# A change to a kernel

A Trainium2 kernel in raw Bass. Each change is traced through the code before it is run; then its result is given, and at the end why.

## The inputs

From the reference program:

~~~python
kernel_name = 'mk_vit_tower_cls_d4_tok_img256_r4_ffa447'
~~~

The reference program's inputs, by name, type and shape:

~~~text
x: float32 [2, 64, 128, 64]
cls_tok: float32 [1, 1, 64]
L0_tok_W: float32 [64, 1152]
L0_attn_x_mix: float32 [6, 64]
L0_attn_W_r: float32 [64, 64]
L0_attn_W_k: float32 [64, 64]
L0_attn_W_v: float32 [64, 64]
L0_attn_W_o: float32 [64, 64]
L0_attn_A_w: float32 [64, 64]
L0_attn_B_w: float32 [64, 64]
L0_attn_b_w: float32 [64]
L0_attn_A_a: float32 [64, 64]
L0_attn_B_a: float32 [64, 64]
L0_attn_b_a: float32 [64]
L0_attn_A_g: float32 [64, 128]
L0_attn_B_g: float32 [128, 64]
L0_attn_k_k: float32 [64]
L0_attn_k_a: float32 [64]
L0_attn_r_k: float32 [64]
L0_attn_gn_w: float32 [64]
L0_attn_gn_b: float32 [64]
L0_ffn_attention_mask: float32 [8, 1, 1, 1024]
L0_ffn_wr: float32 [64, 1]
L0_ffn_br: float32 [1]
L0_ffn_w1: float32 [64, 256]
L0_ffn_b1: float32 [256]
L0_ffn_w2: float32 [256, 64]
L0_ffn_b2: float32 [64]
L1_attn_Wq: float32 [64, 64]
L1_attn_bq: float32 [64]
L1_attn_Wk: float32 [64, 64]
L1_attn_bk: float32 [64]
L1_attn_Wv: float32 [64, 64]
L1_attn_bv: float32 [64]
L1_ffn_ln1_w: float32 [64]
L1_ffn_ln2_w: float32 [64]
L1_ffn_wq: float32 [64, 64]
L1_ffn_wk: float32 [32, 64]
L1_ffn_wv: float32 [32, 64]
L1_ffn_wo: float32 [64, 64]
L1_ffn_router_w: float32 [8, 64]
L1_ffn_w1: float32 [8, 170, 64]
L1_ffn_w2: float32 [8, 64, 170]
L1_ffn_w3: float32 [8, 170, 64]
L2_attn_w_qkv: float32 [192, 64]
L2_attn_w_proj: float32 [64, 64]
L2_attn_qn_w: float32 [2]
L2_attn_kn_w: float32 [2]
L2_ffn_router_w: float32 [32, 64]
L2_ffn_router_b: float32 [32]
L2_ffn_W1: float32 [32, 64, 16]
L2_ffn_b1: float32 [32, 16]
L2_ffn_W2: float32 [32, 16, 64]
L2_ffn_b2: float32 [32, 64]
L3_attn_wq: float32 [512, 65]
L3_attn_wv: float32 [512, 65]
L3_attn_wk: float32 [8, 64]
L3_attn_fanout_w: float32 [64, 65]
L3_attn_a2a: int32 [255]
L3_ffn_gate_w: float32 [64, 8]
L3_ffn_gate_b: float32 [8]
L3_ffn_w1: float32 [8, 64, 256]
L3_ffn_b1: float32 [8, 256]
L3_ffn_w2: float32 [8, 256, 64]
L3_ffn_b2: float32 [8, 64]
~~~

## The kernel

This version passes the check below. Parts that the changes do not touch are left out, as marked.

~~~python
from contextlib import ExitStack
import numpy as np
import concourse.bass as bass
from concourse import mybir
ALU = mybir.AluOpType
ACT = mybir.ActivationFunctionType
F32 = mybir.dt.float32
I32 = mybir.dt.int32
BF16 = mybir.dt.bfloat16
AX = mybir.AxisListType
B = 2
D = 64
SEQ = 1025
P = 114
NT = 9
T = B * NT
PADSEQ = P * NT
COLS = B * PADSEQ
GRP = 3 * P
NG = T // 3
LAST = P - 2
# ... lines 22 to 27 stand in the diff
    def __call__(self, ins):
        self.n += 1
        ins.then_inc(self.sem, 1)
        self.eng.wait_ge(self.sem, self.n)
def constants():
    c = {}
    ident = np.eye(128, dtype=np.float32)
    c["c_ident"] = ident
    c["c_ident2"] = np.concatenate([np.eye(64), np.eye(64)]).astype(np.float32)
    dft = np.zeros((128, 9, 16), np.float64)
    for slot in range(18):
        f, imag = slot % 9, slot // 9
        ang = 2 * np.pi * f * np.arange(16) / 16
        row = (-np.sin(ang) if imag else np.cos(ang)) / 4.0
        dft[(slot % 2) * 64:(slot % 2) * 64 + 64, slot // 2, :] = row
    c["c_dft"] = dft.astype(np.float32)
    s = np.arange(P)[:, None]
    t = np.arange(P)[None, :]
    mid = (s <= MID).astype(np.float64)
    rel = np.stack([(s <= t) - mid, (s < t) - mid], 1)
    c["c_rel"] = rel.astype(np.float32)
# ... lines 49 to 54 left out
    c["c_sub"] = -lev[0].T.astype(np.float32)
    c["c_before"] = (t < s).astype(np.float32)
    rm = np.ones((P, 1), np.float32)
    rm[P - 1] = 0.0
    c["c_rowmask"] = rm
    blk = np.arange(128)
    c["c_block16"] = ((blk[:, None] // 16) == (blk[None, :] // 16)).astype(np.float32)
    inv = 1.0 / 10000.0 ** (np.arange(0, 16, 2, dtype=np.float32) / 16)
    freqs = np.outer(np.arange(PADSEQ, dtype=np.float32), inv)
    cos, sin = np.cos(freqs), np.sin(freqs)
    rope = np.stack([np.concatenate([cos, cos], 1), np.concatenate([-sin, sin], 1)], 1)
    c["c_rope"] = np.ascontiguousarray(rope.reshape(NT, P, 2, 16).transpose(1, 2, 0, 3)).astype(np.float32)
    c["c_negmask"] = np.where(t > s, np.float32(-1e30), np.float32(0))
    e = np.arange(8)
    c["c_before8"] = np.tile((e[None, :] < e[:, None]).astype(np.float32).reshape(1, 8, 8), (P, 1, 1))
    c["c_causal"] = (t >= s).astype(np.float32)
    for n in (8, 32):
        c[f"c_eye{n}"] = np.eye(n, dtype=np.float32)
        c[f"c_first{n}"] = np.tile(np.arange(n, 0, -1, dtype=np.float32)[None, :], (P, 1))
    c["c_token"] = np.ascontiguousarray(np.arange(PADSEQ, dtype=np.float32).reshape(NT, P).T)
# ... lines 75 to 86 stand in the diff
    c["c_expand"] = ex
    return c
def bc(ap, n):
    return ap.unsqueeze(1).to_broadcast([ap.shape[0], n, ap.shape[1]])
def bcl(ap, w):
    return ap.unsqueeze(2).to_broadcast([ap.shape[0], ap.shape[1], w])
class Core:
    def __init__(self, nc, A, ctx):
        self.nc, self.A, self.ctx = nc, A, ctx
        self.ps = ctx.enter_context(nc.psum_tensor("ps", [128, 8, 512], F32))
        self.h = self.sb("h", [P, T, D])
# ... lines 98 to 100 left out
    def sb(self, name, shape, dt=F32, ctx=None):
        return (ctx or self.ctx).enter_context(self.nc.sbuf_tensor(name, shape, dt))
    def sem(self, name):
        self.sems.append(self.nc.alloc_semaphore(name=name))
        return self.sems[-1]
# ... lines 106 to 108 left out
            def _(pool):
                self.nc.clear_and_free_semaphores(self.sems)
# ... lines 111 to 123 left out
        ins = nc.tensor.transpose(K.ps[:, u // 3, (u % 3) * P:(u % 3 + 1) * P],
                                  x[:, 2 * u:2 * u + 2, :].rearrange("p a b -> p (a b)"), K.ident[0:P, 0:P])
        if u % 3 == 2:
            ins.then_inc(done, 1)
def layernorm_dve(nc, dve, link, x, out, tmp, st, var_ready, std_ready, eps=1e-5):
# ... lines 129 to 141 left out
def stage_embed(nc, K, A):
    with ExitStack() as ctx:
        sb = lambda n, s: K.sb("em_" + n, s, ctx=ctx)
        sem = lambda n: K.sem("em_" + n)
        W = sb("W", [64, 1152])
# ... lines 147 to 158 left out
        ps = K.ps
# ... lines 160 to 193 left out
            def _(act):
                act.wait_ge(wt_ps, 1)
                nc.scalar.copy(WT[:, 0:8, :].rearrange("p a b -> p (a b)"), ps[:, 0, :]).then_inc(wt_sb, 1)
                nc.scalar.copy(WT[:, 8, :], ps[:, 1, 0:64]).then_inc(wt_sb, 1)
                act.wait_ge(f_ps, 1)
                nc.scalar.copy(F[:], ps[:, 2, :]).then_inc(f_sb, 1)
                act.wait_ge(wc_ps, 1)
                nc.scalar.copy(Wc[:].rearrange("p (h j) o -> p j h o", h=2),
                               ps[:, 3, :].rearrange("p (j h o) -> p j h o", j=4, h=2)).then_inc(wc_sb, 1)
# ... lines 203 to 243 left out
        sb = lambda n, s: K.sb("rw_" + n, s, ctx=outer)
# ... lines 245 to 257 left out
def rwkv_projections(nc, K, A, TM):
    with ExitStack() as ctx:
        sb = lambda n, s: K.sb("rp_" + n, s, ctx=ctx)
        sem = lambda n: K.sem("rp_" + n)
        ps, ident = K.ps, K.ident
# ... lines 263 to 265 left out
        S = sb("S", [128, 2, PADSEQ + 1])
# ... lines 267 to 272 left out
        w_in, mix_in, z_ok, wmix = sem("w_in"), sem("mix_in"), sem("zeros"), sem("wmix")
        chain, var_ready, std_ready, x_ready, x_twice = (sem("chain"), sem("var"), sem("std"), sem("x"), sem("x_twice"))
# ... lines 275 to 281 left out
            def _(sp):
                for half in range(2):
                    rows = slice(64 * half, 64 * half + 64)
                    for _, name, c, n in order:
                        sp.dma_start(WA[rows, c:c + n], A["L0_attn_" + name]).then_inc(w_in, 16)
                    with nc.allow_non_contiguous_dma(reason="six columns"):
                        sp.dma_start(mix[rows, :], A["L0_attn_x_mix"].rearrange("i d -> d i")).then_inc(mix_in, 16)
                sp.wait_ge(z_ok, 1)
                sp.dma_start(BB[0:64, 0:64], A["L0_attn_B_w"]).then_inc(w_in, 16)
                sp.dma_start(BB[64:128, 64:128], A["L0_attn_B_a"]).then_inc(w_in, 16)
                sp.dma_start(BG[:], A["L0_attn_B_g"]).then_inc(w_in, 16)
            @block.gpsimd
            def _(pool):
                nc.gpsimd.memset(BB[:], 0.0).then_inc(z_ok, 1)
                pool.wait_ge(z_ok, 1)
                nc.gpsimd.memset(S[64:128, :, 0:1], 0.0).then_inc(z_ok, 1)
                pool.wait_ge(z_ok, 2)
                pool.wait_ge(x_ready, 1)
                nc.gpsimd.tensor_copy(x2[:, :, 64:128], x2[:, :, 0:64]).then_inc(x_twice, 1)
# ... lines 301 to 371 left out
def rwkv_scaled(nc, K, A, TM, QT, Bt, Kt, Y, bonus, F):
    with ExitStack() as ctx:
        sb = lambda n, s: K.sb("rs_" + n, s, ctx=ctx)
        sem = lambda n: K.sem("rs_" + n)
        ps, ident = K.ps, K.ident
# ... lines 377 to 379 left out
        kk = sb("kk", [P, T, 64])
# ... lines 381 to 390 left out
        c_in, chain, achain = sem("c_in"), sem("chain"), sem("achain")
        biased, gated, nsq, nroot, logw_ok, cum_ps = (sem("biased"), sem("gated"), sem("nsq"), sem("nroot"),
                                                      sem("logw"), sem("cum_ps"))
        e_ok, scaled, tr_ps, tr_act, tr_dve, lm_ps = (sem("exps"), sem("scaled"), sem("tr_ps"), sem("tr_act"),
# ... lines 395 to 397 left out
        with nc.Block() as block:
            @block.sync
            def _(sp):
                for i, n in enumerate(("b_w", "b_a", "k_k", "k_a", "r_k")):
                    sp.dma_start(rows[:, i, :], row(A["L0_attn_" + n], P)).then_inc(c_in, 16)
                sp.dma_start(rel[:], A["c_rel"]).then_inc(c_in, 16)
                sp.dma_start(sums[:], A["c_sums"]).then_inc(c_in, 16)
            @block.vector
            def _(dve):
# ... lines 407 to 409 left out
                tt(TM[:, :, W_], TM[:, :, W_], bc(rows[:, 0], T), ALU.add).then_inc(biased, 1)
                tt(TM[:, :, A_], TM[:, :, A_], bc(rows[:, 1], T), ALU.add).then_inc(biased, 1)
# ... lines 412 to 427 left out
                tt(KK[:], kk[:], E3[:], ALU.mult).then_inc(scaled, 1)
# ... lines 429 to 478 left out
def rwkv_chunks(nc, K, A, TM, QT, Bt, Kt, Y, F, O):
    with ExitStack() as ctx:
        sb = lambda n, s: K.sb("rc_" + n, s, ctx=ctx)
        ps, ident = K.ps, K.ident
        sem = lambda n: K.sem("rc_" + n)
# ... lines 484 to 490 left out
        c_in, qk_ps, qk_sb, x0, nl_ok = sem("c_in"), sem("qk_ps"), sem("qk_sb"), sem("x0"), sem("nl")
        t1_ps, t1_sb, dx_ps, dx_ok, chain = sem("t1_ps"), sem("t1_sb"), sem("dx_ps"), sem("dx"), sem("chain")
# ... lines 493 to 496 left out
        with nc.Block() as block:
            @block.sync
            def _(sp):
                sp.dma_start(mask4[:], A["c_mask4"]).then_inc(c_in, 16)
                sp.dma_start(lev[:], A["c_levels"]).then_inc(c_in, 16)
                sp.dma_start(sub[:], A["c_sub"]).then_inc(c_in, 16)
# ... lines 503 to 544 left out
            def _(dve):
                link = Chain(dve, chain)
                dve.wait_ge(c_in, 48)
                for t in range(T):
# ... lines 549 to 553 left out
                    nc.vector.tensor_tensor(XX[:, t], XX[:, t], bc(ident[0:P, 0:P], 2), ALU.add).then_inc(x0, 1)
# ... lines 555 to 565 left out
            def _(act):
                for n in range(N):
                    act.wait_ge(t1_ps, n + 1)
                    if n >= GRPS:
                        act.wait_ge(dx_ps, n - GRPS + 1)
                    nc.scalar.copy(flat(T1[:, n % GRPS]), ps[0:P, n % 4, 0:2 * P]).then_inc(t1_sb, 1)
            @block.gpsimd
            def _(pool):
                pool.wait_ge(c_in, 48)
                for k in range(3):
                    s = slice(6 * k, 6 * k + 6)
                    pool.wait_ge(x0, 6 * k + 6)
                    nc.gpsimd.tensor_tensor(NL[:, 0, s], M4[:, s, 0, :], bc(lev[:, 1, :], 6), ALU.mult).then_inc(nl_ok, 1)
                for lvl in range(1, len(LEVELS)):
                    if lvl >= 2:
                        pool.wait_ge(t1_ps, (lvl - 1) * GRPS)
                    nc.gpsimd.tensor_tensor(NL[:, lvl % 2], M4[:, :, 0, :], bc(lev[:, lvl + 1, :], T),
                                            ALU.mult).then_inc(nl_ok, 1)
# ... lines 584 to 676 left out
def rwkv_output(nc, K, A, TM, O, bonus):
    with ExitStack() as ctx:
        sb = lambda n, s: K.sb("ro_" + n, s, ctx=ctx)
        sem = lambda n: K.sem("ro_" + n)
        ps = K.ps
# ... lines 682 to 687 left out
        z_ok = sem("zeros")
        c_in, chain, var_ready, std_ready = sem("c_in"), sem("chain"), sem("var"), sem("std")
# ... lines 690 to 692 left out
            def _(sp):
                sp.dma_start(gn[:, 0, :], row(A["L0_attn_gn_w"], P)).then_inc(c_in, 16)
                sp.dma_start(gn[:, 1, :], row(A["L0_attn_gn_b"], P)).then_inc(c_in, 16)
                sp.wait_ge(z_ok, 1)
                for k in range(2):
                    sp.dma_start(Wo2[64 * k:64 * k + 64, 64 * k:64 * k + 64], A["L0_attn_W_o"]).then_inc(c_in, 16)
            @block.gpsimd
            def _(pool):
                nc.gpsimd.memset(Wo2[:], 0.0).then_inc(z_ok, 1)
# ... lines 702 to 717 left out
            def _(act):
                root_act(nc, act, st[:], var_ready, std_ready)
                for q in range(3):
                    act.wait_ge(tr_ps, q + 1)
                    nc.scalar.copy(OT[:, q], ps[:, q, 0:GRP]).then_inc(tr_sb, 1)
            @block.tensor
            def _(pe):
                pe.wait_ge(o_ok, 1)
                pair_transposes(nc, K, on, tr_ps)
                pe.wait_ge(c_in, 64)
                for q in range(3):
                    pe.wait_ge(tr_sb, q + 1)
                    for k in range(3):
                        ins = nc.tensor.matmul(ps[0:P, 3 + q, 128 * k:128 * k + 128], OT[:, q, k * P:(k + 1) * P],
                                               Wo2[:], start=True, stop=True)
                    ins.then_inc(y_ps, 1)
def stage_depths(nc, K, A):
    KEEP = SEQ // 2 - 1
    with ExitStack() as ctx:
        sb = lambda n, s: K.sb("md_" + n, s, ctx=ctx)
        sem = lambda n: K.sem("md_" + n)
        ps = K.ps
# ... lines 740 to 742 left out
        before = sb("before", [P, P])
# ... lines 744 to 751 left out
        c_in, chain, var_ready, std_ready = sem("c_in"), sem("chain"), sem("var"), sem("std")
# ... lines 753 to 755 left out
        with nc.Block() as block:
            @block.sync
            def _(sp):
                sp.dma_start(wr[:], row(A["L0_ffn_wr"].rearrange("d o -> (d o)"), P)).then_inc(c_in, 16)
                sp.dma_start(br[:], row(A["L0_ffn_br"], P)).then_inc(c_in, 16)
                sp.dma_start(before[:], A["c_before"]).then_inc(c_in, 16)
                sp.dma_start(w1[:], A["L0_ffn_w1"]).then_inc(c_in, 16)
                sp.dma_start(w2[:], A["L0_ffn_w2"].rearrange("(k p) d -> p k d", p=128)).then_inc(c_in, 16)
                with nc.allow_non_contiguous_dma(reason="two columns"):
                    sp.dma_start(b1[:], A["L0_ffn_b1"].rearrange("(k p) -> p k", p=128)).then_inc(c_in, 16)
                sp.dma_start(b2[:], row(A["L0_ffn_b2"], 1)).then_inc(c_in, 16)
# ... lines 767 to 804 left out
            def _(act):
# ... lines 806 to 813 left out
                for n in range(2 * NG):
                    act.wait_ge(hid_ps, n + 1)
                    nc.scalar.activation(HT[:, n % 2, (n // 2) * GRP:(n // 2 + 1) * GRP], ps[:, n % 8, 0:GRP],
                                         ACT.Gelu_apprx_tanh, bias=b1[:, n % 2:n % 2 + 1]).then_inc(hid_sb, 1)
# ... lines 818 to 840 left out
def stage_linear(nc, K, A):
    H = 8
    with ExitStack() as ctx:
        sb = lambda n, s: K.sb("la_" + n, s, ctx=ctx)
        sem = lambda n: K.sem("la_" + n)
        ps = K.ps
# ... lines 847 to 862 left out
        c_in, chain, var_ready, std_ready = sem("c_in"), sem("chain"), sem("var"), sem("std")
# ... lines 864 to 869 left out
        with nc.Block() as block:
# ... lines 871 to 888 left out
            def _(pool):
                nc.gpsimd.memset(XT[64:65, :], 1.0).then_inc(ones_ok, 1)
            @block.vector
            def _(dve):
# ... lines 893 to 912 left out
                tt(blk[:, :, 1], blk[:, :, 1], bc(ps[0:P, 3, 0:128], NT), ALU.subtract).then_inc(kd_ok, 1)
# ... lines 914 to 999 left out
def rms_dve(nc, dve, link, x, out, tmp, st, wrow, var_ready, std_ready, eps=1e-6):
# ... lines 1001 to 1007 left out
def stage_gqa(nc, K, A):
    with ExitStack() as ctx:
        x2 = K.sb("gq_x", [P, T, 64], ctx=ctx)
        W = ExpertWeights(K, ctx)
        gqa_attention(nc, K, A, x2, W)
        moe_top2(nc, K, A, x2, W)
class ExpertWeights:
    NE, FF = 8, 170
    HID = NE * FF
    NCH = -(-HID // 128)
    def __init__(self, K, ctx):
        self.rows = [min(128, self.HID - 128 * c) for c in range(self.NCH)]
        HID, NCH = self.HID, self.NCH
# ... lines 1021 to 1025 left out
    def inputs(self, K, ctx):
        HID, NCH = self.HID, self.NCH
        self.win = K.sb("ew_win", [128, 2, NCH, 128], ctx=ctx)
# ... lines 1029 to 1051 left out
def gqa_prepare(nc, K, A, x2, Q6, QT, KT, V1, WoT, W):
    with ExitStack() as ctx:
        sb = lambda n, s, dt=F32: K.sb("ga_" + n, s, dt, ctx=ctx)
        sem = lambda n: K.sem("ga_" + n)
        ps = K.ps
# ... lines 1057 to 1068 left out
        c_in, chain, var_ready, std_ready = sem("c_in"), sem("chain"), sem("var"), sem("std")
        x_ok, wt_ps, wt_sb, tr_ps, tr_sb = sem("x_ok"), sem("wt_ps"), sem("wt_sb"), sem("tr_ps"), sem("tr_sb")
        qkv_ps, qkv_sb, z_ok, q6_ok, k6_ok, t_ps, t_act, t_dve = (
            sem("qkv_ps"), sem("qkv_sb"), sem("zeros"), sem("q6_ok"), sem("k6_ok"), sem("t_ps"), sem("t_act"),
# ... lines 1073 to 1075 left out
        with nc.Block() as block:
            @block.sync
            def _(sp):
# ... lines 1079 to 1085 left out
                last = 128 * (W.NCH - 1)
                for i, name in enumerate(("w1", "w3")):
                    w = A["L1_ffn_" + name].rearrange("e f d -> (e f) d")
                    for half in range(2):
                        cols = slice(64 * half, 64 * half + 64)
                        sp.dma_start(W.win[:, i, 0:W.NCH - 1, cols],
                                     w[0:last].rearrange("(c p) d -> p c d", p=128)).then_inc(W.in_, 16)
                        sp.dma_start(W.win[0:W.rows[-1], i, W.NCH - 1, cols], w[last:W.HID]).then_inc(W.in_, 16)
# ... lines 1094 to 1097 left out
            def _(pool):
                nc.gpsimd.memset(WT[:], 0.0).then_inc(w_zero, 1)
                pool.wait_ge(w_zero, 1)
                nc.gpsimd.memset(WoT[:], 0.0).then_inc(w_zero, 1)
                pool.wait_ge(w_zero, 2)
                nc.gpsimd.memset(K6[:, :, :, 96:99], 1.0).then_inc(z_ok, 1)
                pool.wait_ge(z_ok, 1)
                nc.gpsimd.memset(Q6[:, :, :, 96:99], 0.0).then_inc(z_ok, 1)
                pool.wait_ge(z_ok, 2)
                nc.gpsimd.memset(V1[:], 1.0).then_inc(z_ok, 1)
            @block.vector
            def _(dve):
# ... lines 1110 to 1121 left out
                tt(xh[:], xh[:], bc(lnw[:], T), ALU.mult).then_inc(x_ok, 1)
# ... lines 1123 to 1196 left out
def gqa_maxima(nc, K, A, Q6, QT, KT, W):
    NH = 4
    with ExitStack() as ctx:
        sb = lambda n, s, dt=F32: K.sb("gm_" + n, s, dt, ctx=ctx)
        sem = lambda n: K.sem("gm_" + n)
        ps = K.ps
# ... lines 1203 to 1208 left out
        c_in, z_ok, chain, s_ps, max_ok, aug_ok, t_ps, t_act, t_dve = (
            sem("c_in"), sem("zeros"), sem("chain"), sem("s_ps"), sem("max_ok"), sem("aug_ok"), sem("t_ps"),
# ... lines 1211 to 1224 left out
            def _(sp):
                sp.dma_start(neg[:], A["c_negmask"]).then_inc(c_in, 16)
# ... lines 1227 to 1336 left out
def gqa_attend(nc, K, A, QT, KT, V1, WoT, x2):
# ... lines 1338 to 1348 left out
    with ExitStack() as ctx:
        sb = lambda n, s, dt=F32: K.sb("gt_" + n, s, dt, ctx=ctx)
        sem = lambda n: K.sem("gt_" + n)
        ps = K.ps
# ... lines 1353 to 1357 left out
        s_ps, exp_ok, mask_ok, av_ps, y_sb, yt_ps, y_ok = (sem("s_ps"), sem("exp_ok"), sem("mask_ok"), sem("av_ps"),
                                                           sem("y_sb"), sem("yt_ps"), sem("y_ok"))
        tr_ps, tr_sb, o_ps, chain = sem("tr_ps"), sem("tr_sb"), sem("o_ps"), sem("chain")
        with nc.Block() as block:
            @block.gpsimd
            def _(pool):
                for n, (b, c, j, hp) in enumerate(units):
                    if j >= 3 * c:
                        pool.wait_ge(exp_ok, n + 1)
                        d = PT[:, n % 4, :, 0:P]
                        nc.gpsimd.affine_select(out=d, in_=d, compare_op=ALU.is_ge, fill=0.0, base=0,
                                                pattern=[[0, 2], [1, P]], channel_multiplier=-1).then_inc(mask_ok, 1)
            @block.vector
            def _(dve):
                link = Chain(dve, chain)
                def normalise(a):
# ... lines 1374 to 1377 left out
                    nc.vector.tensor_tensor(Yt[:, 3 * a:3 * a + 3].rearrange("p t h e -> p (t h) e"), y[:, :, 0:16],
                                            bcl(r, 16), ALU.mult).then_inc(y_ok, 1)
                for a in range(NG):
                    dve.wait_ge(av_ps, last_of[a] + 1)
# ... lines 1382 to 1392 left out
            def _(act):
                for n, (b, c, j, hp) in enumerate(units):
                    w = GRP - max(0, j - 3 * c) * P
                    act.wait_ge(s_ps, n + 1)
                    if n >= 4:
                        act.wait_ge(av_ps, n - 3)
                    b0 = 2 * (n % 2)
                    nc.scalar.activation(PT[:, n % 4, :, 0:w], ps[0:P, b0:b0 + 2, 0:w], ACT.Exp,
                                         scale=0.25).then_inc(exp_ok, 1)
# ... lines 1402 to 1405 left out
            def _(pe):
                def weigh(n):
# ... lines 1408 to 1410 left out
                    pe.wait_ge(exp_ok, n + 1)
# ... lines 1412 to 1419 left out
                    ins.then_inc(av_ps, 1)
# ... lines 1421 to 1428 left out
                for n in range(N + 4):
                    if n < N:
                        b, c, j, hp = units[n]
                        if n >= 2:
                            pe.wait_ge(exp_ok, n - 1)
# ... lines 1434 to 1455 left out
def moe_top2(nc, K, A, x2, W):
    NE, HID, NCH, rows = W.NE, W.HID, W.NCH, W.rows
    KW = 96
    with ExitStack() as ctx:
        sb = lambda n, s, dt=F32: K.sb("mt_" + n, s, dt, ctx=ctx)
        sem = lambda n: K.sem("mt_" + n)
        ps = K.ps
# ... lines 1463 to 1480 left out
        c_in, chain, var_ready, std_ready, pch = (sem("c_in"), sem("chain"), sem("var"), sem("std"),
# ... lines 1482 to 1488 left out
        with nc.Block() as block:
            @block.sync
            def _(sp):
                sp.dma_start(lnw[:], row(A["L1_ffn_ln2_w"], P)).then_inc(c_in, 16)
                sp.dma_start(before8[:], A["c_before8"]).then_inc(c_in, 16)
                sp.dma_start(exf[:], A["c_expand"]).then_inc(c_in, 16)
            @block.gpsimd
            def _(pool):
                link = Chain(pool, pch)
                link(nc.gpsimd.memset(lp[:], 0.0))
                pool.wait_ge(c_in, 48)
                link(nc.gpsimd.tensor_copy(ex[:], exf[:]))
            @block.vector
            def _(dve):
# ... lines 1503 to 1523 left out
                tt(lg[:], ps[0:P, 6, 0:T * NE].rearrange("p (t e) -> p t e", e=NE), bcl(s1[:, 0], NE),
                   ALU.subtract).then_inc(lg_ok, 1)
# ... lines 1526 to 1529 left out
                mine = lg[:].unsqueeze(3).to_broadcast([P, T, NE, NE])
# ... lines 1531 to 1591 left out
            def _(pe):
# ... lines 1593 to 1609 left out
                def down(n):
# ... lines 1611 to 1615 left out
                    half = 64 * (n % 2)
# ... lines 1617 to 1657 left out
def pairs_prepare(nc, K, A, Q12, K12, V1, wpT, QZ):
    with ExitStack() as ctx:
        sb = lambda n, s, dt=F32: K.sb("pp_" + n, s, dt, ctx=ctx)
        sem = lambda n: K.sem("pp_" + n)
        ps = K.ps
# ... lines 1663 to 1679 left out
        c_in, chain, var_ready, std_ready = sem("c_in"), sem("chain"), sem("var"), sem("std")
        x_ok, wt_ps, wt_sb, tr_ps, tr_sb = sem("x_ok"), sem("wt_ps"), sem("wt_sb"), sem("tr_ps"), sem("tr_sb")
        qkv_ps, qkv_sb, z_ok, m_ok, r_ok = sem("qkv_ps"), sem("qkv_sb"), sem("zeros"), sem("m_ok"), sem("r_ok")
        with nc.Block() as block:
            @block.sync
            def _(sp):
                for k in range(2):
                    sp.dma_start(W3[:, :, k], A["L2_attn_w_qkv"].rearrange("(a o) d -> o a d", a=3)).then_inc(c_in, 16)
                sp.dma_start(wp[:], A["L2_attn_w_proj"]).then_inc(c_in, 16)
                sp.dma_start(qkw[:, 0], row(A["L2_attn_qn_w"], P)).then_inc(c_in, 16)
                sp.dma_start(qkw[:, 1], row(A["L2_attn_kn_w"], P)).then_inc(c_in, 16)
            @block.gpsimd
            def _(pool):
                nc.gpsimd.memset(WT[:], 0.0).then_inc(pad_ok, 1)
                pool.wait_ge(pad_ok, 1)
                nc.gpsimd.memset(Q12[:, :, :, 12:32], 0.0).then_inc(z_ok, 1)
                pool.wait_ge(z_ok, 1)
                nc.gpsimd.memset(K12[:, :, :, 12:32], 0.0).then_inc(z_ok, 1)
                pool.wait_ge(z_ok, 2)
                nc.gpsimd.memset(V1[:], 1.0).then_inc(z_ok, 1)
                pool.wait_ge(z_ok, 3)
                nc.gpsimd.memset(QZ[:], 0.0).then_inc(z_ok, 1)
# ... lines 1702 to 1774 left out
def pairs_attend(nc, K, A, Q12, K12, V1, QZ, Y):
# ... lines 1776 to 1795 left out
    RING = 4
    TURNS = {2: ("q", 0), 6: ("q", 1), 10: ("k", 0), 14: ("k", 1)}
    with ExitStack() as ctx:
        sb = lambda n, s, dt=F32: K.sb("pt_" + n, s, dt, ctx=ctx)
        sem = lambda n: K.sem("pt_" + n)
        ps = K.ps
# ... lines 1802 to 1805 left out
        c_in, id_ok, tr_ps, tr_sb = sem("c_in"), sem("id_ok"), sem("tr_ps"), sem("tr_sb")
        s_ps, exp_ok, mask_ok, av_ps, y_sb = sem("s_ps"), sem("exp_ok"), sem("mask_ok"), sem("av_ps"), sem("y_sb")
        with nc.Block() as block:
            @block.sync
            def _(sp):
                sp.dma_start(causal[:], A["c_causal"]).then_inc(c_in, 16)
            @block.vector
            def _(dve):
# ... lines 1814 to 1832 left out
                for n, (bh, c, kind, items) in enumerate(units):
                    if kind:
                        dve.wait_ge(exp_ok, n + 1)
# ... lines 1836 to 1847 left out
                    if n == last_of[bh * 3 + c]:
                        dve.wait_ge(av_ps, n + 1)
# ... lines 1850 to 1854 left out
            def _(act):
                for n, (bh, c, kind, items) in enumerate(units):
                    w = 4 * P if kind else GRP
                    b0 = 3 * (n % 2)
                    act.wait_ge(s_ps, n + 1)
                    if n >= RING:
                        act.wait_ge(av_ps, n - RING + 1)
                    nc.scalar.activation(PT[:, n % RING, :, 0:w], ps[0:P, b0:b0 + 3, 0:w], ACT.Exp,
                                         scale=SCALE).then_inc(exp_ok, 1)
            @block.tensor
            def _(pe):
# ... lines 1866 to 1877 left out
                def weigh(n):
                    bh, c, kind, items = units[n]
                    ac = bh * 3 + c
                    pe.wait_ge(exp_ok, n + 1)
# ... lines 1882 to 1885 left out
                    for k, (bank, slot, q, j, i) in enumerate(items):
                        w = GRP - i * P
                        v0 = 3 * (4 * (bh % HG) + q)
                        last = kind == 2 and q not in [item[2] for item in items[k + 1:]]
# ... lines 1890 to 1893 left out
                    ins.then_inc(av_ps, 1)
# ... lines 1895 to 1897 left out
                for n in range(N + 3):
                    if n < N:
                        bh, c, kind, items = units[n]
                        if n % per == 0:
                            pe.wait_ge(tr_sb, 4 * bh + 4)
                        if n >= 2:
                            pe.wait_ge(exp_ok, n - 1)
# ... lines 1905 to 1915 left out
def pairs_project(nc, K, A, Y, wpT):
    with ExitStack() as ctx:
        sb = lambda n, s, dt=F32: K.sb("po_" + n, s, dt, ctx=ctx)
        sem = lambda n: K.sem("po_" + n)
        ps = K.ps
# ... lines 1921 to 1923 left out
        chain, tr_ps, y_ok, yt_ps, yt_sb, o_ps, h_ok = (sem("chain"), sem("tr_ps"), sem("y_ok"), sem("yt_ps"),
                                                        sem("yt_sb"), sem("o_ps"), sem("h_ok"))
        PAIRS = 3
        with nc.Block() as block:
# ... lines 1928 to 1960 left out
            def _(dve):
# ... lines 1962 to 1966 left out
                for t in range(T):
# ... lines 1968 to 1972 left out
                    nc.vector.tensor_tensor(Yt[:, t], y[:, :, 0:2], bcl(r, 2), ALU.mult).then_inc(y_ok, 1)
# ... lines 1974 to 1977 left out
            def _(act):
                for g in range(NG):
                    act.wait_ge(yt_ps, g + 1)
                    if g >= 2:
                        act.wait_ge(o_ps, g - 1)
                    nc.scalar.copy(YT[:, g % 2], ps[0:64, 6, 0:GRP]).then_inc(yt_sb, 1)
def routed(nc, K, A, pre, E, FF, names, capacity):
    BIG = 1e30
    HID = E * FF
    NCH = HID // 128
    rw, rb, w1n, b1n, w2n, b2n = names
    XR = 96
    RING = 8
    with ExitStack() as ctx:
        sb = lambda n, s, dt=F32: K.sb(pre + n, s, dt, ctx=ctx)
        sem = lambda n: K.sem(pre + n)
        ps = K.ps
# ... lines 1995 to 2009 left out
        c_in, wz_ok, chain, var_ready, std_ready = sem("c_in"), sem("wz_ok"), sem("chain"), sem("var"), sem("std")
        x_ok, tr_ps, tr_sb, w1_ok, rw_ps, rw_sb = (sem("x_ok"), sem("tr_ps"), sem("tr_sb"), sem("w1_ok"),
                                                   sem("rw_ps"), sem("rw_sb"))
        lg_ps, one_ok, xo_ps, xo_sb, z_ok = sem("lg_ps"), sem("one_ok"), sem("xo_ps"), sem("xo_sb"), sem("zeros")
# ... lines 2014 to 2023 left out
        with nc.Block() as block:
# ... lines 2025 to 2044 left out
            def _(pool):
                nc.gpsimd.memset(xo[:, :, 64:XR], 0.0).then_inc(z_ok, 1)
                pool.wait_ge(z_ok, 1)
                nc.gpsimd.memset(W1[64:XR], 0.0).then_inc(z_ok, 1)
                pool.wait_ge(z_ok, 2)
                nc.gpsimd.memset(b2[64:XR], 0.0).then_inc(z_ok, 1)
            @block.vector
            def _(dve):
# ... lines 2053 to 2061 left out
                tt(w, w, bcl(eye[64:64 + E], FF), ALU.add).then_inc(w1_ok, 1)
# ... lines 2063 to 2069 left out
                if capacity:
                    tt(lg[:], lg[:], bcl(s1[:, 0], E), ALU.subtract).then_inc(e_ok, 1)
# ... lines 2072 to 2079 left out
                tt(xo[:, :, 64:64 + E], key[:], bcl(s1[:, 1], E), ALU.is_equal).then_inc(one_ok, 1)
# ... lines 2081 to 2118 left out
                for g in range(NG):
                    for c in range(NCH):
                        n = g * NCH + c
                        if n % 2:
                            dve.wait_ge(up_ps, n + 1)
                            if n >= RING:
                                dve.wait_ge(dn_ps, n - RING + 1)
# ... lines 2126 to 2131 left out
            def _(act):
# ... lines 2133 to 2149 left out
                for g in range(NG):
                    for c in range(0, NCH, 2):
                        n = g * NCH + c
                        act.wait_ge(up_ps, n + 1)
                        if n >= RING:
                            act.wait_ge(dn_ps, n - RING + 1)
                        nc.scalar.activation(H[:, n % RING], ps[:, n % 4, 0:GRP], ACT.Relu).then_inc(re_act, 1)
# ... lines 2157 to 2160 left out
            def _(pe):
# ... lines 2162 to 2183 left out
                def down(n):
# ... lines 2185 to 2191 left out
                    nc.tensor.matmul(o, W2[:, c], H[:, n % RING], start=(c == 1), stop=(c >= NCH - 2)).then_inc(dn_ps, 1)
# ... lines 2193 to 2218 left out
NSEL = 255
SELP = 256
def stage_distance(nc, K, A):
    with ExitStack() as ctx:
        sb = lambda n, s, dt=F32: K.sb("ds_" + n, s, dt, ctx=ctx)
# ... lines 2224 to 2227 left out
        with ExitStack() as inner:
            si = lambda n, s, dt=F32: K.sb("di_" + n, s, dt, ctx=inner)
            QH = si("QH", [128, 8, SELP])
            KH, NK = si("KH", [128, 8, SELP]), si("NK", [128, 8, SELP])
            VR = si("VR", [128, B, 4, 8, 65])
            KS = si("KS", [128, B, 4, 4])
            distance_prepare(nc, K, A, xn, SelT, fT, QH, KH, NK, VR, KS)
            distance_attend(nc, K, A, QH, KH, NK, VR, KS, acc)
        distance_output(nc, K, A, xn, SelT, fT, acc)
def distance_prepare(nc, K, A, xn, SelT, fT, QH, KH, NK, VR, KS):
    with ExitStack() as ctx:
        sb = lambda n, s, dt=F32: K.sb("dp_" + n, s, dt, ctx=ctx)
        sem = lambda n: K.sem("dp_" + n)
        ps = K.ps
        tmp, st = sb("tmp", [P, T, 64]), sb("st", [P, 4, T])
        ai, ci = sb("ai", [P, NSEL], I32), sb("ci", [128, 2], I32)
        af, cf = sb("af", [P, SELP]), sb("cf", [128, 2])
        tok, tokrow = sb("tok", [P, NT]), sb("tokrow", [128, PADSEQ])
        Sel = sb("Sel", [P, NT, SELP])
        wq, wv, fo = sb("wq", [128, 4, 65]), sb("wv", [128, 4, 65]), sb("fo", [64, 65])
# ... lines 2248 to 2253 stand in the diff
        XG1 = sb("XG1", [65, B, SELP])
        XD = sb("XD", [65, B, 4, 128])
        c_in, z_ok, chain, var_ready, std_ready = sem("c_in"), sem("zeros"), sem("chain"), sem("var"), sem("std")
# ... lines 2257 to 2259 left out
        with nc.Block() as block:
            @block.sync
            def _(sp):
                sp.dma_start(ai[:], row(A["L3_attn_a2a"], P)).then_inc(c_in, 16)
                sp.dma_start(ci[:, 0:1], A["L3_attn_a2a"][0:128].unsqueeze(1)).then_inc(c_in, 16)
                sp.dma_start(ci[0:127, 1:2], A["L3_attn_a2a"][128:NSEL].unsqueeze(1)).then_inc(c_in, 16)
# ... lines 2266 to 2270 left out
                with nc.allow_non_contiguous_dma(reason="four columns"):
                    for h in range(2):
                        sp.dma_start(wk[64 * h:64 * h + 64],
# ... lines 2274 to 2279 stand in the diff
                pool.wait_ge(z_ok, 1)
                nc.gpsimd.memset(XG1[64:65, :, NSEL:SELP], 0.0).then_inc(z_ok, 1)
            @block.vector
            def _(dve):
                link = Chain(dve, chain)
                tt = nc.vector.tensor_tensor
                layernorm_dve(nc, dve, link, K.h[:], xn[:, :, 0:64], tmp[:], st[:], var_ready, std_ready)
# ... lines 2287 to 2293 stand in the diff
                for i in range(NT):
                    nc.vector.tensor_scalar(Sel[:, i], af[:], tok[:, i:i + 1], None, ALU.is_equal).then_inc(sel_ok, 1)
                for k in range(2):
                    nc.vector.tensor_scalar(SelT[:, k], tokrow[:], cf[:, k:k + 1], None, ALU.is_equal)
                for b in range(B):
                    dve.wait_ge(g_ps, b + 1)
                    link(nc.vector.tensor_copy(XG2[:, b], ps[:, 2 + b, 0:SELP]))
# ... lines 2301 to 2308 left out
                for u in range(8):
                    link(nc.vector.tensor_scalar(KH[:, u], XG2[:, u // 4], wk[:, u % 4:u % 4 + 1], None, ALU.mult))
                link(nc.vector.tensor_scalar(NK[:], KH[:], -1.0, None, ALU.mult))
                for b in range(B):
                    for k in range(4):
                        n = 4 * b + k
                        if n == 0:
# ... lines 2316 to 2322 stand in the diff
            @block.scalar
            def _(act):
                root_act(nc, act, st[:], var_ready, std_ready)
# ... lines 2326 to 2329 left out
                for u in range(8):
                    act.wait_ge(q_ps, u + 1)
                    nc.scalar.copy(QH[:, u], ps[:, u % 4, 0:SELP]).then_inc(q_sb, 1)
                for n in range(8):
                    act.wait_ge(v_ps, n + 1)
                    for h in range(2):
                        ins = nc.scalar.activation(
                            VR[:, n // 4, n % 4, h:8:2, 0:64],
                            ps[:, 4 + n % 4, :].rearrange("p (a h w) -> p a h w", h=2, w=64)[:, :, h], ACT.Copy,
                            scale=half[:, h:h + 1])
# ... lines 2340 to 2346 stand in the diff
                nc.tensor.transpose(ps[0:65, 7, 0:64], fo[:], K.ident[0:64, 0:64]).then_inc(w_ps, 1)
                pe.wait_ge(sel_ok, NT)
                pe.wait_ge(x_ok, 1)
                for b in range(B):
                    for i in range(NT):
                        ins = nc.tensor.matmul(ps[:, 2 + b, 0:SELP], xn[:, b * NT + i, :], Sel[:, i],
# ... lines 2353 to 2356 left out
                for u in range(8):
                    if u >= 4:
                        pe.wait_ge(q_sb, u - 3)
                    nc.tensor.matmul(ps[:, u % 4, 0:SELP], WqT[:, 128 * (u % 4):128 * (u % 4) + 128], XG1[:, u // 4],
# ... lines 2361 to 2366 left out
                for n in range(8):
                    if n >= 4:
                        pe.wait_ge(v_sb, n - 3)
# ... lines 2370 to 2403 stand in the diff
                sp.dma_start(win[:], A["c_window"]).then_inc(c_in, 16)
                sp.dma_start(own[:], A["c_own"]).then_inc(c_in, 16)
            @block.vector
            def _(dve):
                link = Chain(dve, chain)
                def gather(u):
# ... lines 2410 to 2416 stand in the diff
                                ins = nc.vector.tensor_scalar(acc[:, b, d], o[:, h, 0:64], rec[:, d, h:h + 1], None,
                                                              ALU.mult)
                            else:
                                ins = nc.vector.scalar_tensor_tensor(acc[:, b, d], o[:, h, 0:64], rec[:, d, h:h + 1],
                                                                     acc[:, b, d], ALU.mult, ALU.add)
                            if h == 0:
# ... lines 2423 to 2486 stand in the diff
    with ExitStack() as ctx:
        sb = lambda n, s, dt=F32: K.sb("dq_" + n, s, dt, ctx=ctx)
        sem = lambda n: K.sem("dq_" + n)
        ps = K.ps
# ... lines 2491 to 2498 left out
            def _(pool):
                nc.gpsimd.memset(YT[64:65], 1.0).then_inc(one_ok, 1)
# ... lines 2501 to 2520 left out
            def _(act):
                for g in range(NG):
                    act.wait_ge(s_ps, g + 1)
                    nc.scalar.activation(flat(sig, g), ps[0:P, g, 0:192], ACT.Sigmoid, scale=1.702).then_inc(sig_ok, 1)
                for g in range(NG):
                    act.wait_ge(tr_ps, g + 1)
                    nc.scalar.copy(YT[0:64, g * GRP:(g + 1) * GRP], ps[0:64, g, 0:GRP]).then_inc(tr_sb, 1)
            @block.vector
            def _(dve):
                nc.vector.tensor_tensor(K.h[:], K.h[:], xn[:, :, 0:64], ALU.add).then_inc(x_ok, 1)
                for g in range(NG):
                    dve.wait_ge(sig_ok, g + 1)
                    nc.vector.tensor_tensor(flat(y, g), ps[0:P, g, 0:192], flat(sig, g), ALU.mult).then_inc(y_ok, 1)
                dve.wait_ge(x_ok, 1)
                for g in range(NG):
                    dve.wait_ge(o_ps, g + 1)
                    nc.vector.tensor_tensor(flat(K.h, g), ps[0:P, g, 0:192], flat(K.h, g), ALU.add)
# ... lines 2538 to 2549 left out
            def _(sp):
                for b in range(B):
                    sp.dma_start(out[b, 0:8 * P, :].rearrange("(t p) d -> p t d", p=P),
                                 K.h[:, b * NT:b * NT + 8, :]).then_inc(written, 16)
                    sp.dma_start(out[b, 8 * P:SEQ, :], K.h[0:P - 1, b * NT + 8, :]).then_inc(written, 16)
                sp.wait_ge(written, 64)
# ... lines 2556 to 2570 left out
~~~

## The check

Each version is built for the chip and then run in the instruction-level simulator with its race detector on. The run must end, and the outputs must be finite and agree with the reference within bounds. A version can fail by a data race, a semaphore race, a deadlock, NaN or inf, wrong values, a read of memory that it has not written, or a refusal by the build. The simulator fills memory that was never written with NaN and refuses most reads of bytes that still belong to an earlier tile. The race detector takes semaphore waits and drains, with what follows from them, as order. Queue order serves between TensorE's matmuls and transposes, except in the row-tile case below; on another engine it does not order a compute instruction's write after an earlier compute instruction's read, whatever the distance. It also counts as data races, when nothing orders them, two engines on one PSUM bank and 32-partition quadrant, reads included; two matmuls from different row tiles of one tiling mode into one bank and quadrant; and two Pool instructions in which different Q7 cores both read or both write the same 16 partitions, the cores being counted from each operand's start partition. A wait on an engine's compute instruction covers its earlier compute instructions. Most reads of SBUF or PSUM bytes last written under another tensor's name are refused, padding included.

## Change 1, to the kernel above

~~~diff
--- before.py
+++ after.py
@@ -22,6 +22,7 @@
 DECAY = -0.6065306597126334
 MID = 56
 LEVELS = (2, 4, 8, 16, 32, 64)
+PATTERN = ("DPADPADAPDAPDAPD", "DAPDDAPDADPDAPDA")
 class Chain:
     def __init__(self, eng, sem):
         self.eng, self.sem, self.n = eng, sem, 0
@@ -75,12 +76,15 @@
     c["c_tokenrow"] = np.arange(PADSEQ, dtype=np.float32)
     half = (np.arange(128) // 16) % 2
     c["c_half"] = np.stack([half == 0, half == 1], 1).astype(np.float32)
-    win = np.zeros((128, 47), np.float32)
-    win[:64, 15] = 2.0
-    win[64:, 31] = 2.0
+    win = np.zeros((128, 2, 47), np.float32)
+    for i in range(2):
+        win[:64, i, 15] = 1.0 + i
+        win[64:, i, 31] = 1.0 + i
     c["c_window"] = win
-    own = -((np.arange(128)[:, None] // 64) == half[None, :]).astype(np.float32)
-    c["c_own"] = np.stack([own, np.where(np.isin(np.arange(128), (111, 127)), 0, own)], 1).astype(np.float32)
+    maxed = np.array([[PATTERN[i][r % 16] != "A" for r in range(128)] for i in range(2)])
+    own = ((np.arange(128)[:, None] // 64) == half[None, :])
+    c["c_own"] = -np.stack([own & maxed[i][None, :] for i in range(2)], 1).astype(np.float32)
+    c["c_sign"] = np.stack([maxed.T & (half == h)[:, None] for h in range(2)], 2).astype(np.float32)
     ex = np.zeros((96, 8 * 170), np.float32)
     for k in range(24):
         ex[k, (k % 8) * 170:(k % 8 + 1) * 170] = 1.0
@@ -2248,6 +2252,7 @@
         WqT, WvT = sb("WqT", [65, 512]), sb("WvT", [65, 512])
         wk = sb("wk", [128, 4])
         half = sb("half", [128, 2])
+        sign = sb("sign", [128, 2, 2])
         wkT = sb("wkT", [64, 8])
         kh = sb("kh", [128, 2, 4])
         XG2 = sb("XG2", [128, B, SELP])
@@ -2274,6 +2279,7 @@
                                      A["L3_attn_wk"].rearrange("(p h) c -> h c p", h=2)[h]).then_inc(c_in, 16)
                     sp.dma_start(wkT[:], A["L3_attn_wk"].rearrange("h c -> c h")).then_inc(c_in, 16)
                 sp.dma_start(half[:], A["c_half"]).then_inc(c_in, 16)
+                sp.dma_start(sign[:], A["c_sign"]).then_inc(c_in, 16)
             @block.gpsimd
             def _(pool):
                 nc.gpsimd.memset(XG1[64:65], 1.0).then_inc(z_ok, 1)
@@ -2287,7 +2293,7 @@
                 nc.vector.tensor_copy(xn[:, :, 64:128], xn[:, :, 0:64]).then_inc(x_ok, 1)
                 link(nc.vector.memset(af[:], -1.0))
                 link(nc.vector.memset(cf[:], -1.0))
-                dve.wait_ge(c_in, 192)
+                dve.wait_ge(c_in, 208)
                 link(nc.vector.tensor_copy(af[:, 0:NSEL], ai[:]))
                 link(nc.vector.tensor_copy(cf[:, 0:1], ci[:, 0:1]))
                 link(nc.vector.tensor_copy(cf[0:127, 1:2], ci[0:127, 1:2]))
@@ -2316,7 +2322,7 @@
                             dve.wait_ge(ks_ps, 1)
                         ks = ps[:, 0, 8 * n:8 * n + 8].rearrange("p (a h) -> p a h", h=2)
                         for h in range(2):
-                            link(nc.vector.tensor_scalar(kh[:, h], ks[:, :, h], half[:, h:h + 1], -0.125, ALU.mult,
+                            link(nc.vector.tensor_scalar(kh[:, h], ks[:, :, h], sign[:, k % 2, h:h + 1], 0.125, ALU.mult,
                                                          ALU.mult))
                         link(tt(KS[:, b, k], kh[:, 0], kh[:, 1], ALU.add))
                         nc.vector.tensor_copy(VR[:, b, k, :, 64].rearrange("p (a h) -> p a h", h=2), bc(half[:], 4))
@@ -2340,7 +2346,7 @@
                     ins.then_inc(v_sb, 1)
             @block.tensor
             def _(pe):
-                pe.wait_ge(c_in, 192)
+                pe.wait_ge(c_in, 208)
                 for i, w in enumerate((wq, wv)):
                     for k in range(4):
                         nc.tensor.transpose(ps[0:65, i, 128 * k:128 * k + 128], w[:, k], K.ident[:])
@@ -2370,34 +2376,27 @@
                     nc.tensor.matmul(ps[:, 4 + n % 4, :], XD[:, n // 4, n % 4], WvT[:],
                                      start=True, stop=True).then_inc(v_ps, 1)
 def distance_attend(nc, K, A, QH, KH, NK, VR, KS, acc):
-    RING = 24
-    ACT_SHARE = (1, 4, 6, 9)
-    items = []
-    for u in range(8):
-        for k in range(4):
-            for i in range(64):
-                q, m = i % 4, i // 4
-                if 64 * k + 16 * q + m < NSEL:
-                    items.append((u, k, q, m))
-    mine = [n % 10 in ACT_SHARE for n in range(len(items))]
-    before = [0]
-    for a in mine:
-        before.append(before[-1] + a)
-    end = {}
-    for n, (u, k, q, m) in enumerate(items):
-        end[4 * u + k] = n + 1
+    RING = 8
+    groups = [(u, k, m) for u in range(8) for k in range(4) for m in range(16)]
+    by = [PATTERN[k % 2][m] for u, k, m in groups]
+    made = {e: [0] for e in "DAP"}
+    for n in range(len(groups)):
+        for e in "DAP":
+            made[e].append(made[e][-1] + (by[n] == e))
+    keys = lambda k, m: 3 if (k, m) == (3, 15) else 4
     with ExitStack() as ctx:
         sb = lambda n, s, dt=F32: K.sb("da_" + n, s, dt, ctx=ctx)
         sem = lambda n: K.sem("da_" + n)
         ps = K.ps
-        win = sb("win", [128, 47])
+        win = sb("win", [128, 2, 47])
         own = sb("own", [128, 2, 128])
-        AD = sb("AD", [128, RING, SELP])
+        AD = sb("AD", [128, RING, 4, SELP])
         PP = sb("PP", [128, 8, SELP])
         rec = sb("rec", [128, 2, 2])
-        c_in, ad_act, ad_dve, red_ps, exp_ok, av_ps, av_sb, chain = (
-            sem("c_in"), sem("ad_act"), sem("ad_dve"), sem("red_ps"), sem("exp_ok"), sem("av_ps"), sem("av_sb"),
-            sem("chain"))
+        c_in, qa_ok, red_ps, exp_ok, av_ps, av_sb, chain = (
+            sem("c_in"), sem("qa_ok"), sem("red_ps"), sem("exp_ok"), sem("av_ps"), sem("av_sb"), sem("chain"))
+        ad_dve, ad_act, ad_pool = sem("ad_dve"), sem("ad_act"), sem("ad_pool")
+        QD, QA = (ps[:, 6 + i, :].rearrange("p (i t) -> p i t", i=2) for i in range(2))
         with nc.Block() as block:
             @block.sync
             def _(sp):
@@ -2410,7 +2409,7 @@
                     b = u // 4
                     for d in range(2):
                         dve.wait_ge(av_ps, 2 * u + d + 1)
-                        o = ps[:, 4 + (2 * u + d) % 4, 0:130].rearrange("p (h w) -> p h w", h=2)
+                        o = ps[:, 4 + d, 0:130].rearrange("p (h w) -> p h w", h=2)
                         link(nc.vector.reciprocal(rec[:, d], o[:, :, 64]))
                         for h in range(2):
                             if u % 4 == 0 and h == 0:
@@ -2423,64 +2422,86 @@
                                 link(ins)
                         ins.then_inc(av_sb, 1)
                     dve.wait_ge(av_sb, 2 * u + 2)
-                for n, (u, k, q, m) in enumerate(items):
-                    if not mine[n]:
+                for n, (u, k, m) in enumerate(groups):
+                    if k == 0 and m == 0:
+                        link(nc.vector.tensor_copy(QD[:, u % 2], QH[:, u]))
+                    if by[n] == "D":
                         if n >= RING:
                             dve.wait_ge(red_ps, n - RING + 1)
-                        s = 64 * k + 16 * q + m
-                        nc.vector.tensor_scalar(AD[:, n % RING], QH[:, u], KH[:, u, s:s + 1], 0.0, ALU.subtract,
+                        kk = KH[:, u, 64 * k + m:64 * k + m + 49:16]
+                        nc.vector.tensor_tensor(AD[:, n % RING], bc(QD[:, u % 2], 4), bcl(kk, SELP),
                                                 ALU.max).then_inc(ad_dve, 1)
-                    if k == 1 and u and n + 1 == end[4 * u + 1]:
+                    if (k, m) == (1, 8) and u:
                         gather(u - 1)
                 gather(7)
             @block.scalar
             def _(act):
                 def exps(e):
-                    act.wait_ge(red_ps, end[e])
+                    act.wait_ge(red_ps, 16 * e + 16)
                     if e >= 8:
                         act.wait_ge(av_ps, 2 * (e // 4 - 1))
                     nc.scalar.activation(PP[:, e % 8], ps[:, e % 4, 0:SELP], ACT.Exp, scale=-0.125,
                                          bias=KS[:, e // 16, e % 4, e // 4 % 4:e // 4 % 4 + 1]).then_inc(exp_ok, 1)
-                for n, (u, k, q, m) in enumerate(items):
-                    if mine[n]:
+                for n, (u, k, m) in enumerate(groups):
+                    if k == 0 and m == 0:
+                        nc.scalar.copy(QA[:, u % 2], QH[:, u]).then_inc(qa_ok, 1)
+                        act.wait_ge(qa_ok, u + 1)
+                    if by[n] == "A":
                         if n >= RING:
                             act.wait_ge(red_ps, n - RING + 1)
-                        s = 64 * k + 16 * q + m
-                        nc.scalar.activation(AD[:, n % RING], QH[:, u], ACT.Relu,
-                                             bias=NK[:, u, s:s + 1]).then_inc(ad_act, 1)
-                    e = 4 * u + k
-                    if e and n == end[e - 1] + 20:
-                        exps(e - 1)
+                        for q in range(keys(k, m)):
+                            s = 64 * k + 16 * q + m
+                            ins = nc.scalar.activation(AD[:, n % RING, q], QA[:, u % 2], ACT.Abs,
+                                                       bias=NK[:, u, s:s + 1])
+                        ins.then_inc(ad_act, 1)
+                    if m == 5 and n >= 16:
+                        exps(4 * u + k - 1)
                 exps(31)
+            @block.gpsimd
+            def _(pool):
+                for n, (u, k, m) in enumerate(groups):
+                    if by[n] == "P":
+                        if n >= RING:
+                            pool.wait_ge(red_ps, n - RING + 1)
+                        for q in range(4):
+                            s = 64 * k + 16 * q + m
+                            ins = nc.gpsimd.tensor_scalar(AD[:, n % RING, q], QH[:, u], KH[:, u, s:s + 1], None,
+                                                          ALU.max)
+                        ins.then_inc(ad_pool, 1)
             @block.tensor
             def _(pe):
                 pe.wait_ge(c_in, 32)
                 def weigh(u):
                     pe.wait_ge(exp_ok, 4 * u + 4)
                     for d in range(2):
-                        if u >= 2:
-                            pe.wait_ge(av_sb, 2 * u + d - 3)
+                        if u:
+                            pe.wait_ge(av_sb, 2 * u + d - 1)
                         for k in range(4):
-                            ins = nc.tensor.matmul(ps[:, 4 + (2 * u + d) % 4, 0:130],
+                            ins = nc.tensor.matmul(ps[:, 4 + d, 0:130],
                                                    PP[:, (4 * u + k) % 8, 128 * d:128 * d + 128],
                                                    VR[:, u // 4, k, 2 * (u % 4):2 * (u % 4) + 2, :]
                                                    .rearrange("p h w -> p (h w)"), start=(k == 0), stop=(k == 3))
                         ins.then_inc(av_ps, 1)
-                for n, (u, k, q, m) in enumerate(items):
-                    if mine[n]:
-                        pe.wait_ge(ad_act, before[n + 1])
+                for n, (u, k, m) in enumerate(groups):
+                    e = 4 * u + k
+                    if m == 0:
+                        if e >= 4:
+                            pe.wait_ge(exp_ok, e - 3)
+                        nc.tensor.matmul(ps[:, e % 4, 0:SELP], own[:, k % 2], QH[:, u], start=True, stop=False,
+                                         skip_group_check=True)
+                    if by[n] == "D":
+                        pe.wait_ge(ad_dve, made["D"][n + 1])
+                    elif by[n] == "A":
+                        pe.wait_ge(ad_act, made["A"][n + 1])
                     else:
-                        pe.wait_ge(ad_dve, n + 1 - before[n + 1])
-                    e = 4 * u + k
-                    if m == 0 and q == 0 and e >= 4:
-                        pe.wait_ge(exp_ok, e - 3)
-                    if m == 0 and q == 0:
-                        nc.tensor.matmul(ps[:, e % 4, 0:SELP], own[:, k // 3], QH[:, u], start=True, stop=False,
-                                         skip_group_check=True)
-                    last = m == (14 if (k, q) == (3, 3) else 15)
-                    nc.tensor.matmul(ps[32 * q:32 * q + 32, e % 4, 0:SELP], win[:, 15 - m:47 - m], AD[:, n % RING],
-                                     start=False, stop=last, skip_group_check=True).then_inc(red_ps, 1)
-                    if u and n + 1 == end[4 * u]:
+                        pe.wait_ge(ad_pool, made["P"][n + 1])
+                    w = win[:, int(by[n] != "A"), 15 - m:47 - m]
+                    for q in range(keys(k, m)):
+                        last = m == (14 if (k, q) == (3, 3) else 15)
+                        ins = nc.tensor.matmul(ps[32 * q:32 * q + 32, e % 4, 0:SELP], w, AD[:, n % RING, q],
+                                               start=False, stop=last, skip_group_check=True)
+                    ins.then_inc(red_ps, 1)
+                    if (k, m) == (0, 15) and u:
                         weigh(u - 1)
                 weigh(7)
 def distance_output(nc, K, A, xn, SelT, fT, acc):
~~~

### Trace

1. Hunks in order.
 - `PATTERN` is added: two 16-letter strings.
 - `c_window` becomes [128,2,47], `c_own` gets pattern masks, and `c_sign` [128,2,2] is new.
 - Prepare: tile `sign`, one more DMA on `c_in`, two waits going 192 to 208, and the `kh` scale changed.
 - Attend: `groups`, `made` and `keys` replace the item lists; AD is [128,8,4,256]; `QD`/`QA` sit in PSUM banks 6/7; `qa_ok` and `ad_pool` are added.
 - DVE: a QD copy, `tensor_tensor` max, gather from banks 4+d.
 - ACT: a QA copy, Abs, `exps` at m == 5.
 - Pool: a new producer.
 - PE: own matmul ahead of the AD wait, up to four window matmuls per group, `weigh` on banks 4 and 5.

2. Constants. "DPADPADAPDAPDAPD" and "DAPDDAPDADPDAPDA" both count 16. In `-np.stack(...).astype(np.float32)` the cast binds before the minus, so no boolean is negated. `c_own` is [c, i, r], 128x2x128, matching `own`. `c_sign` stacks two (128,2) arrays on axis 2 into [r, i, h], matching `sign[:, k % 2, h:h + 1]`.

3. Is the formula still the distance? Before, relu(q-k) with weight 2, minus q, and bias -0.125 sum(k). Now D and P give max(q,k): 2max - q - k = |q-k|. With exp scale -0.125, the -k part becomes +0.125 sum(k), which is the new scale. A gives |q-k| through `QA` plus `NK` = -KH, weight `win[:, 0]` = 1.0, and needs own = 0 and sign = 0. `win[:, int(by[n] != "A")]` picks 2.0 for D and P.
 Row check: columns 15-m to 46-m put the first head at row 32q+m and the second at 32q+16+m, so r % 16 = m and half = (r//16)%2. `maxed[i][r]` therefore tests the same letter as `by`, with i = k % 2 on both sides. Consistent.

4. Key 255 is absent. Group (3,15) has letter PATTERN[1][15] = "A", and `keys` gives 3, so q = 3 is neither written nor read by PE. Rows 111 and 127 have own 0 for pattern 1, as the old `isin` did for k = 3. For k = 1 these rows now have own 0 too, but there `keys` = 4 and the Abs value supplies the distance. The last D or P column in k = 3 is m = 14: 206 to a slice end of 255, giving 206, 222, 238, 254. In bounds. `last` for q = 3 falls at m = 14 and otherwise at 15.

5. `c_in` in prepare: 192 was twelve DMAs; `sign` makes thirteen, 208. DVE waits 208 before reading `sign`; PE waits 208. ACT's early lines are left out; its printed reads of `half` follow `v_ps`, hence PE's wait. All bytes of `sign` are written by the DMA.

6. Operands. DVE `tensor_tensor` takes one PSUM input (`QD`) and one SBUF input (`kk`); the Trainium skill's "PSUM" page bars only a second tensor input from PSUM. Shapes are [128,4,256] for both inputs and for the output. ACT's Abs reads PSUM with a [128,1] bias, legal; its copy and the DVE copy write fp32 to PSUM. Pool touches only AD, QH and KH, all SBUF. Each producer covers 128 partitions from 0.

7. Do two engines share a bank? Bank 6: DVE only. Bank 7: ACT only. Banks 0-3: PE writes, ACT's exp reads. Banks 4-5: PE writes, DVE reads. For e = 4, PE waits `exp_ok` 1, that is exps(0), before the own matmul on bank 0. exps(e) waits `red_ps` 16e+16, after all sixteen groups of e. For bank 4 at u = 1, d = 0, PE waits `av_sb` 1, the end of gather(0) for d = 0; at u = 7, d = 1 it waits 14, gather(6) complete. No overlap.

8. Same-engine rewrite of `QD[:, u % 2]`: the u = 2 copy overwrites what D groups of u = 0 read. Queue order does not serve here. DVE's last D groups in u = 1 wait `red_ps` near 120, which follows PE's wait on `ad_dve` for every D group of u = 0, all n below 64. The fresh copy is followed by the link's wait before the next read.
 For ACT, A groups of u = 1 wait similarly through `ad_act`, and `qa_ok` u+1 covers the new copy. Both carry through to u = 7.

9. AD slots. Group 8 uses slot 0 and waits `red_ps` 1, group 0 consumed. Group 511 uses slot 7 and waits 504. The former writer may be another engine, but PE waited for it before incrementing `red_ps`, so write after write is ordered too. `ins.then_inc` sits on the last of a group's three or four ACT or Pool instructions and covers earlier ones. PE waits `made[...][n+1]`, which counts this group. Each ad semaphore has one incrementing engine, so no foreign increment can fill it.

10. PP slots: exps(8) rewrites slot 0 and waits `av_ps` 2, both halves of weigh(0). exps(31) waits 12, weigh(5), whose slots 4-7 are the ones reused.

11. Can it stall? ACT issues exps(e) at group 16(e+1)+5 and needs `red_ps` 16e+16, whose A groups are already issued. PE at group 16e needs exps(e-4), issued near group 16(e-3)+5, and the ring reaches that far. weigh(u-1) after group 64u+15 needs `exp_ok` 4u, whose last is issued at 64u+5. gather(u-1) at 64u+24 needs that weigh, and every D group PE needs for it is already issued. exps(8) at n = 149 needs weigh(0), at n = 79. At the end: exps(31), weigh(7), gather(7). No cycle.

12. PSUM bits: own with `start=True` covers 128 rows and columns 0:256 of the bank; the window matmuls then accumulate with K = 128, one row tile. The own matmul now precedes the AD wait, but reads only `own`, behind PE's `c_in` 32 wait, and QH, finished in the previous block.

13. Space: AD grows from 24 KiB to 32 KiB. Printed neighbours are QH, KH, NK and PP at 8 KiB each and VR about 16 KiB; growth is small against 208 KiB.

14. No fault survives. The riskiest new access is the rewrite of `QD`/`QA` two units later, closed by `wait_ge(red_ps, n - RING + 1)` in the unit between. Remaining doubt lies in simulator support for Abs and Pool's pointer-scalar max. The forecast is a pass.

Verdict before the run: it passes the check (chance of passing: 88 in 100).

### Result

The version passed the check. It also gave the right result on a Trainium2 chip.

## Why change 1 passed

A near version failed with a data race:

~~~text
PsumBankConflict: PSUM bank conflict (core 0): Activation READ(ps) and the earlier DVE READ(ps) both use PSUM bank 6, partitions 0-31, and nothing orders them: the earlier instruction is DVE instruction #1520 and engine Activation is only synchronized with DVE instructions through #1517.
Prior Instruction I-12646 : DVE TensorTensor out=[dt.float32@da_AD_set+6144:[[8192, 128], [1, 1024]]] in=[dt.float32@ps_set+3072:[[4096, 128], [0, 4], [1, 256]], dt.float32@di_KH_set+6:[[2048, 128], [16, 4], [0, 256]]] op=AluOpType.max  update:S[da_ad_dve]++1
[cut]
~~~

From that version to this one:

~~~diff
--- before.py
+++ after.py
@@ -2394,8 +2394,8 @@
         PP = sb("PP", [128, 8, SELP])
         rec = sb("rec", [128, 2, 2])
-        c_in, qp_ok, red_ps, exp_ok, av_ps, av_sb, chain = (
-            sem("c_in"), sem("qp_ok"), sem("red_ps"), sem("exp_ok"), sem("av_ps"), sem("av_sb"), sem("chain"))
+        c_in, qa_ok, red_ps, exp_ok, av_ps, av_sb, chain = (
+            sem("c_in"), sem("qa_ok"), sem("red_ps"), sem("exp_ok"), sem("av_ps"), sem("av_sb"), sem("chain"))
         ad_dve, ad_act, ad_pool = sem("ad_dve"), sem("ad_act"), sem("ad_pool")
-        QP = ps[:, 6, :].rearrange("p (i t) -> p i t", i=2)
+        QD, QA = (ps[:, 6 + i, :].rearrange("p (i t) -> p i t", i=2) for i in range(2))
         with nc.Block() as block:
             @block.sync
@@ -2425,10 +2425,10 @@
                 for n, (u, k, m) in enumerate(groups):
                     if k == 0 and m == 0:
-                        dve.wait_ge(qp_ok, u + 1)
+                        link(nc.vector.tensor_copy(QD[:, u % 2], QH[:, u]))
                     if by[n] == "D":
                         if n >= RING:
                             dve.wait_ge(red_ps, n - RING + 1)
                         kk = KH[:, u, 64 * k + m:64 * k + m + 49:16]
-                        nc.vector.tensor_tensor(AD[:, n % RING], bc(QP[:, u % 2], 4), bcl(kk, SELP),
+                        nc.vector.tensor_tensor(AD[:, n % RING], bc(QD[:, u % 2], 4), bcl(kk, SELP),
                                                 ALU.max).then_inc(ad_dve, 1)
                     if (k, m) == (1, 8) and u:
@@ -2443,8 +2443,8 @@
                     nc.scalar.activation(PP[:, e % 8], ps[:, e % 4, 0:SELP], ACT.Exp, scale=-0.125,
                                          bias=KS[:, e // 16, e % 4, e // 4 % 4:e // 4 % 4 + 1]).then_inc(exp_ok, 1)
-                nc.scalar.copy(QP[:, 0], QH[:, 0]).then_inc(qp_ok, 1)
                 for n, (u, k, m) in enumerate(groups):
                     if k == 0 and m == 0:
-                        act.wait_ge(qp_ok, u + 1)
+                        nc.scalar.copy(QA[:, u % 2], QH[:, u]).then_inc(qa_ok, 1)
+                        act.wait_ge(qa_ok, u + 1)
                     if by[n] == "A":
                         if n >= RING:
@@ -2452,11 +2452,7 @@
                         for q in range(keys(k, m)):
                             s = 64 * k + 16 * q + m
-                            ins = nc.scalar.activation(AD[:, n % RING, q], QP[:, u % 2], ACT.Abs,
+                            ins = nc.scalar.activation(AD[:, n % RING, q], QA[:, u % 2], ACT.Abs,
                                                        bias=NK[:, u, s:s + 1])
                         ins.then_inc(ad_act, 1)
-                    if (k, m) == (3, 0) and u < 7:
-                        if u:
-                            act.wait_ge(red_ps, 64 * u)
-                        nc.scalar.copy(QP[:, (u + 1) % 2], QH[:, u + 1]).then_inc(qp_ok, 1)
                     if m == 5 and n >= 16:
                         exps(4 * u + k - 1)
~~~

The easiest place to break was the PSUM copy of the query, which DVE reads for its "D" groups and ACT for its "A" groups. The deciding rule, in the checker text, the message and the Trainium skill's "PSUM" page, is that two engines may not access one bank and quadrant unordered, reads included.

`QD, QA = (ps[:, 6 + i, :]... for i in range(2))` gives DVE bank 6 and ACT bank 7. Each engine also fills its own copy.

The near version had `QP = ps[:, 6, :]`, read by DVE's max and ACT's Abs. Its message names DVE #1520 reading `ps_set+3072`, which is 6 x 512, bank 6. `di_KH_set+6` and `da_AD_set+6144` place it at group 6, slot 6, a "D" group of u = 0. The Activation reader is not printed; likely it is an Abs. `qp_ok` ordered only the copy before its readers, and nothing ordered these two reads; the `red_ps` ring waits reach back only to groups at least eight earlier.

Reuse two units later holds as well. Before the u = 2 copy, DVE's group 126 waits `red_ps` 119 and ACT's group 127 waits 120, both past every group of u = 0.

The trace in hindsight. Step 7 decided it: bank 6 DVE only, bank 7 ACT only, with banks 0-5 ordered by `exp_ok`, `red_ps`, `av_ps` and `av_sb`. Step 8 closes the rewrite of each half. Recounts agree: group 511 waits 504, exps(31) waits 12, PE's `av_sb` waits reach 14, and AD is 32 KiB. Step 5 took twelve DMAs from the constant 192, since some are left out, and left ACT's early lines open. Step 14 ranked the half rewrite above the sharing of a bank by two readers, where the near version actually failed. The pass settles its doubts about simulator support for Abs and Pool's max; the chip run gave the right result too.

To carry over. When a change puts an operand in PSUM for two engines to read, check that each engine has its own bank or its own quadrants of it, or that their reads are ordered; a wait on the producer does not order the readers.
